# A change to a kernel

A Trainium2 kernel in raw Bass. Each change is traced through the code before it is run; then its result is given, and at the end why.

## The inputs

From the reference program:

~~~python
kernel_name = 'mk_decoder_postln_d1_seqx_r8_ba56e5'
~~~

The reference program's inputs, by name, type and shape:

~~~text
x: float32 [16, 128, 128]
ctx_1024: float32 [16, 128, 128]
L0_attn_W_in: float32 [512, 128]
L0_attn_b_in: float32 [512]
L0_attn_conv_w: float32 [256, 1, 3]
L0_attn_conv_b: float32 [256]
L0_attn_W_x: float32 [96, 256]
L0_attn_W_dt: float32 [256, 64]
L0_attn_b_dt: float32 [256]
L0_attn_A_log: float32 [256, 16]
L0_attn_W_out: float32 [128, 256]
L0_attn_b_out: float32 [128]
L0_xattn_Wq: float32 [128, 128]
L0_xattn_Wk: float32 [128, 128]
L0_xattn_Wv: float32 [128, 128]
L0_xattn_Wo: float32 [128, 128]
L0_ffn_w1: float32 [128, 512]
L0_ffn_b1: float32 [512]
L0_ffn_w2: float32 [512, 128]
L0_ffn_b2: float32 [128]
~~~

## The kernel

This version passes the check below. Parts that the changes do not touch are left out, as marked.

~~~python
from contextlib import ExitStack
import concourse.bass as bass
from concourse import mybir
ALU = mybir.AluOpType
ACT = mybir.ActivationFunctionType
AX = mybir.AxisListType
F32 = mybir.dt.float32
BF16 = mybir.dt.bfloat16
PER_PAIR = {
    "xT_loaded": 16, "xtok_loaded": 16, "ctxT_loaded": 16, "out_stored": 16,
    "xc_psum": 1, "xc_sb": 2, "conv_a": 2, "conv_b": 2, "conv_done": 2, "u_ready": 1,
    "res_psum": 1, "res_biased": 1, "gate_ready": 1,
    "xp_psum": 1, "dlt_sb": 1, "bc_sb": 1, "z_psum": 1, "z_used": 4, "e_ready": 1, "w_ready": 1,
    "lnw_ready": 1, "corr_ready": 1, "log1p_ready": 1, "delta_part": 1, "delta_ready": 1, "du_ready": 1,
    "duT_psum": 1, "duT_sb": 1,
    "decay_ready": 32, "diag_ready": 8, "dbu_psum": 16, "state_ready": 16, "stateT_psum": 16, "y_acc": 32,
    "y_summed": 1, "y_gated": 1, "yT_psum": 1, "yT_sb": 1, "xbias_ready": 1, "proj_psum": 1,
    "sum1_ready": 1, "stats1": 2, "carried1": 1, "moments1": 2, "lnvar1": 1, "rguess1": 1, "newton1": 2, "rstd1": 1, "x1_ready": 2,
    "x1T_psum": 1, "x1T_sb": 1, "kv_psum": 1, "kT_sb": 1, "v_sb": 1, "q_psum": 1, "q_sb": 1,
    "kbd_ready": 8, "scores_psum": 8, "max_ready": 8, "nmax_ready": 8, "prob_ready": 32,
    "probT_psum": 8, "probT_sb": 8, "pv_psum": 8, "rsum_ready": 1, "ctx_ready": 1,
    "ctxv_psum": 1, "ctxv_sb": 1, "oproj_psum": 1,
# ... lines 23 to 28 left out
def decoder_kernel(nc, x, xT, ctxT, WinT, bin_conv, bin_gate, conv_w, conv_b, WxT, WdtT, b_dt, A_log, WoutT,
                   b_out, WqT, WkT, WvT, WoT, w1, b1, w2, b2, ident_in, mask_in, headmask_in, out):
    NB, L, D = x.shape
    P = 128
    NBLK = 2
    DI = NBLK * P
    NST = A_log.shape[2]
    RANK = WdtT.shape[0]
    CHUNK = 32
    PB = 2
    T = PB * L
    NP = NB // PB
    NG = NST // 4
    UNITS = NG * PB
    H, HD = 16, 8
    HG = H // 4
    NF = w1.shape[1] // P
    SCALE = float(HD) ** -0.5
    EPS = 1e-5
    FIX = 256.0
    RND = 1.5 * 2.0 ** 23
    KNOT = 64.0
    RND_KNOT = RND * KNOT
    assert L == P and D == P and DI == 256 and NP % 2 == 0
    with ExitStack() as ctx:
        def sb(name, shape, dt=F32):
            return ctx.enter_context(nc.sbuf_tensor(name, shape, dt))
        def bank(name):
            return ctx.enter_context(nc.psum_tensor(name, [P, 512], F32))
        S = {n: ctx.enter_context(nc.semaphore(n)) for n in PER_PAIR}
        weights_loaded = ctx.enter_context(nc.semaphore("weights_loaded"))
        consts_ready = ctx.enter_context(nc.semaphore("consts_ready"))
        zeros_ready = ctx.enter_context(nc.semaphore("zeros_ready"))
        aexp_ready = ctx.enter_context(nc.semaphore("aexp_ready"))
        def due(name, i, count):
            return i * PER_PAIR[name] + count
        def known(i):
            return isinstance(i, int)
# ... lines 67 to 77 left out
        Wout_sb = sb("Wout_sb", [P, NBLK, D])
        bout_sb = sb("bout_sb", [P, D])
        Wq_sb = sb("Wq_sb", [P, D])
        Wk_sb = sb("Wk_sb", [P, D])
        Wv_sb = sb("Wv_sb", [P, D])
        Wo_sb = sb("Wo_sb", [P, D])
# ... lines 84 to 89 left out
        ident = sb("ident", [P, P])
# ... lines 91 to 101 left out
        xbias = sb("xbias", [P, PB, D])
        ctxT_sb = sb("ctxT_sb", [P, T])
# ... lines 104 to 109 left out
        gate = [sb(f"gate{k}", [P, PB, DI]) for k in range(2)]
        dlt_sb = sb("dlt_sb", [RANK, T])
        bc = [sb(f"bc{k}", [P, PB, 2 * NST]) for k in range(2)]
# ... lines 113 to 119 left out
        delta = [sb(f"delta{k}", [P, NBLK, T]) for k in range(2)]
        du = sb("du", [P, NBLK, T])
        duT = [sb(f"duT{k}", [P, PB, DI]) for k in range(2)]
        decay = sb("decay", [P, NBLK, NG, PB, 4, L])
        diag = [sb(f"diag{k}", [P, 4, L]) for k in range(2)]
# ... lines 125 to 128 left out
        yT_sb = sb("yT_sb", [P, NBLK, T])
        sum1, sum2, sum3 = (sb(f"sum{k}", [P, PB, D]) for k in (1, 2, 3))
        x1, x2, x3 = (sb(f"x{k}", [P, PB, D]) for k in (1, 2, 3))
# ... lines 132 to 136 left out
        rstd = {k: sb(f"rstd_{k}", [P, PB]) for k in (1, 2, 3)}
        x1T_sb = sb("x1T_sb", [P, T])
        kT_sb = sb("kT_sb", [P, T])
        q_sb = sb("q_sb", [P, T])
        kbd = sb("kbd", [P, PB, H, L])
        vaug = sb("vaug", [P, PB, H, HD + 1])
        smax = sb("smax", [P, 8, 4])
        nmax = sb("nmax", [P, 8, 4])
        prob = [sb(f"prob{k}", [P, 4, L]) for k in range(2)]
        probT = [sb(f"probT{k}", [P, 4, L]) for k in range(2)]
        rsum = sb("rsum", [P, PB, H])
        ctxv = sb("ctxv", [P, PB, H, HD])
        ctxvT = sb("ctxvT", [P, T])
        x2T_sb = sb("x2T_sb", [P, T])
# ... lines 151 to 157 left out
        hq = sb("hq", [P, NF, T])
        fo = sb("fo", [P, PB, D])
        fr = sb("fr", [P, PB, D])
        DB = bank("DB")
        HT = [bank("HT0"), bank("HT1")]
        PM = bank("PM")
        SC = [bank("SC0"), bank("SC1")]
        PT = bank("PT")
        PO = bank("PO")
        loads = [
            (Win_sb[:], WinT), (bconv_in[:], bin_conv), (bgate_in[:], bin_gate.partition_broadcast(P)),
            (cw_sb[:], conv_w), (cb_sb[:], conv_b), (Wx_sb[:], WxT), (Wdt_sb[:], WdtT), (bdt_sb[:], b_dt),
# ... lines 170 to 174 left out
        ALL_WEIGHTS = 16 * len(loads)
        CONSTS = 5
        ZEROS = 7
        x_pairs = x.rearrange("(g b) t c -> g t b c", b=PB)
        out_pairs = out.rearrange("(g b) t c -> g t b c", b=PB)
        SLOTS = 3 * UNITS
        ATT = [37 + j + j // 3 for j in range(8)]
        def plan(*steps):
            slots = {}
            for place, name, arg in steps:
                slots.setdefault(place % SLOTS, []).append((place // SLOTS, name, arg))
            return slots
        def run(eng, steps, unit, do):
            def turn(i, par):
                for n in range(UNITS):
                    for part in range(3):
                        if not known(i) or 0 <= i < NP:
                            unit(i, par, n, part)
                        for lag, name, arg in steps.get(3 * n + part, []):
                            if not known(i) or 0 <= i - lag < NP:
                                do(name, arg, i - lag, (par + lag) % 2)
            for i in (-1, 0, 1, 2):
                turn(i, i % 2)
            with eng.Fori(0, (NP - 4) // 2) as g:
                turn(2 * g + 3, 1)
                turn(2 * g + 4, 0)
            for i in (NP - 1, NP, NP + 1):
                turn(i, i % 2)
        block = ctx.enter_context(nc.Block())
        @block.sync
        def _(sp):
            def load_xT(i):
                if not known(i) or i > 0:
                    sp.wait_ge(S["res_psum"], due("res_psum", i - 1, 1))
                sp.dma_start(xT_sb[:].rearrange("p (g t) -> p g t", g=1),
                             xT[:, bass.ds(i, 1), :]).then_inc(S["xT_loaded"], 16)
            def load_xtok(i):
                if not known(i) or i > 0:
                    sp.wait_ge(S["xbias_ready"], due("xbias_ready", i - 1, 1))
                sp.dma_start(xtok[:].rearrange("p (g b) c -> p g b c", g=1),
                             x_pairs[bass.ds(i, 1)].rearrange("g t b c -> t g b c")).then_inc(S["xtok_loaded"], 16)
            def load_ctxT(i):
                if not known(i) or i > 0:
                    sp.wait_ge(S["kv_psum"], due("kv_psum", i - 1, 1))
                sp.dma_start(ctxT_sb[:].rearrange("p (g t) -> p g t", g=1),
                             ctxT[:, bass.ds(i, 1), :]).then_inc(S["ctxT_loaded"], 16)
            def store(i):
                sp.wait_ge(S["x3_ready"], due("x3_ready", i, 2))
                sp.dma_start(out_pairs[bass.ds(i, 1)].rearrange("g t b c -> t g b c"),
                             x3[:].rearrange("p (g b) c -> p g b c", g=1)).then_inc(S["out_stored"], 16)
            def turn(i):
                if not known(i) or i + 2 < NP:
                    load_xT(i + 2)
                if not known(i) or 0 < i < NP:
                    load_xtok(i)
                    load_ctxT(i)
                if not known(i) or i >= 2:
                    store(i - 2)
            load_xT(0)
            for dst, src in loads:
                sp.dma_start(dst, src).then_inc(weights_loaded, 16)
            load_xtok(0)
            load_ctxT(0)
            for i in (-1, 0, 1, 2):
                turn(i)
            with sp.Fori(3, NP - 2) as i:
                turn(i)
            for i in range(NP - 2, NP + 2):
                turn(i)
            sp.wait_ge(S["out_stored"], 16 * NP)
        @block.tensor
        def _(pe):
# ... lines 247 to 249 left out
            def input_terms(i, par, n, db):
                pe.wait_ge(S["duT_sb"], due("duT_sb", i, 1))
                pe.wait_ge(S["diag_ready"], due("diag_ready", i, n + 1))
                if n > 0 or db > 0:
                    pe.wait_ge(S["state_ready"], due("state_ready", i, 2 * n + db))
                elif not known(i) or i > 0:
                    pe.wait_ge(S["state_ready"], due("state_ready", i - 1, 16))
                mm(DB[:], duT[par][:, n % PB, db * P:(db + 1) * P], diag[n % 2][:].rearrange("p a t -> p (a t)"),
                   start=True, stop=True).then_inc(S["dbu_psum"], 1)
            def transpose_states(i, n):
                pe.wait_ge(S["state_ready"], due("state_ready", i, 2 * n + 2))
                for k in range(2):
                    if n > 0:
                        pe.wait_ge(S["y_acc"], due("y_acc", i, 4 * (n - 1) + 2 * k + 2))
                    elif not known(i) or i > 0:
                        pe.wait_ge(S["y_acc"], due("y_acc", i - 1, 28 + 2 * k + 2))
                    for m in range(2):
                        for db in range(NBLK):
                            last = pe.transpose(HT[k][:, (2 * m + db) * P:(2 * m + db + 1) * P],
                                                state[n % 2][:, db, 2 * k + m, :], ident[:])
                    last.then_inc(S["stateT_psum"], 1)
            def unit(i, par, n, part):
                if part == 0:
                    input_terms(i, par, n, 1)
                elif part == 1 and n + 1 < UNITS:
                    input_terms(i, par, n + 1, 0)
                elif part == 2:
                    transpose_states(i, n)
            def do(step, arg, i, par):
                if step == "terms":
                    input_terms(i, par, 0, 0)
                if step == "xc":
                    pe.wait_ge(S["xT_loaded"], due("xT_loaded", i, 16))
                    if not known(i) or i >= 4:
                        pe.wait_ge(S["ffn_biased"], due("ffn_biased", i - 4, 1))
                    elif i >= 1:
                        pe.wait_ge(S["duT_sb"], due("duT_sb", i - 1, 1))
# ... lines 287 to 290 left out
                if step == "res":
                    pe.wait_ge(S["xc_sb"], due("xc_sb", i, 2))
                    for b in range(PB):
                        last = mm(PM[:, b * DI:(b + 1) * DI], xT_sb[:, b * L:(b + 1) * L], Win_sb[:, DI:2 * DI],
                                  start=True, stop=True)
                    last.then_inc(S["res_psum"], 1)
                if step == "xp":
                    pe.wait_ge(S["u_ready"], due("u_ready", i, 1))
                    pe.wait_ge(S["res_biased"], due("res_biased", i, 1))
                    for db in range(NBLK):
                        mm(PM[0:RANK, 0:T], Wx_sb[:, db, 0:RANK], u_sb[:, db, :], start=(db == 0), stop=(db == 1))
                    for b in range(PB):
# ... lines 303 to 312 left out
                    last.then_inc(S["z_psum"], 1)
                if step == "duT":
                    pe.wait_ge(S["du_ready"], due("du_ready", i, 1))
                    pe.wait_ge(S["z_used"], due("z_used", i, 4))
                    for b in range(PB):
                        for db in range(NBLK):
                            last = pe.transpose(PM[:, (2 * b + db) * P:(2 * b + db + 1) * P],
                                                du[:, db, b * L:(b + 1) * L], ident[:])
                    last.then_inc(S["duT_psum"], 1)
                if step == "yT":
                    pe.wait_ge(S["y_gated"], due("y_gated", i, 1))
                    if not known(i) or i > 0:
                        pe.wait_ge(S["probT_sb"], due("probT_sb", i - 1, 8))
                    for db in range(NBLK):
                        for b in range(PB):
                            last = pe.transpose(PT[:, (2 * db + b) * P:(2 * db + b + 1) * P],
                                                yg[:, b, db * P:(db + 1) * P], ident[:])
                    last.then_inc(S["yT_psum"], 1)
                if step == "proj":
                    pe.wait_ge(S["yT_sb"], due("yT_sb", i, 1))
                    for b in range(PB):
                        for db in range(NBLK):
                            last = mm(PT[:, b * D:(b + 1) * D], yT_sb[:, db, b * L:(b + 1) * L], Wout_sb[:, db, :],
                                      start=(db == 0), stop=(db == 1))
                    last.then_inc(S["proj_psum"], 1)
                if step == "kv":
                    pe.wait_ge(S["ctxT_loaded"], due("ctxT_loaded", i, 16))
                    pe.wait_ge(S["sum1_ready"], due("sum1_ready", i, 1))
                    mm(PT[:, 0:T], Wk_sb[:], ctxT_sb[:], start=True, stop=True)
                    for b in range(PB):
                        last = mm(PT[:, T + b * D:T + (b + 1) * D], ctxT_sb[:, b * L:(b + 1) * L], Wv_sb[:],
                                  start=True, stop=True)
                    last.then_inc(S["kv_psum"], 1)
                if step == "x1T":
                    pe.wait_ge(S["x1_ready"], due("x1_ready", i, 2))
                    pe.wait_ge(S["kT_sb"], due("kT_sb", i, 1))
                    pe.wait_ge(S["v_sb"], due("v_sb", i, 1))
                    for b in range(PB):
                        last = pe.transpose(PT[:, b * L:(b + 1) * L], x1[:, b, :], ident[:])
                    last.then_inc(S["x1T_psum"], 1)
                if step == "q":
                    pe.wait_ge(S["x1T_sb"], due("x1T_sb", i, 1))
                    mm(PT[:, 0:T], Wq_sb[:], x1T_sb[:], start=True, stop=True).then_inc(S["q_psum"], 1)
                if step == "scores":
                    j, (b, hg) = arg, divmod(arg, HG)
                    pe.wait_ge(S["q_sb"], due("q_sb", i, 1))
                    pe.wait_ge(S["kbd_ready"], due("kbd_ready", i, j + 1))
                    if j >= 2:
                        pe.wait_ge(S["prob_ready"], due("prob_ready", i, 4 * (j - 1)))
                    elif not known(i) or i > 0:
                        pe.wait_ge(S["h_scaled"], due("h_scaled", i - 1, 2 * j + 2))
                    mm(SC[j % 2][:], q_sb[:, b * L:(b + 1) * L],
# ... lines 365 to 368 left out
                if step == "probT":
                    j = arg
                    pe.wait_ge(S["prob_ready"], due("prob_ready", i, 4 * j + 4))
                    if j > 0:
                        pe.wait_ge(S["probT_sb"], due("probT_sb", i, j))
                    for h in range(4):
                        last = pe.transpose(PT[:, h * L:(h + 1) * L], prob[j % 2][:, h, :], ident[:])
                    last.then_inc(S["probT_psum"], 1)
                if step == "pv":
                    j, (b, hg) = arg, divmod(arg, HG)
                    pe.wait_ge(S["probT_sb"], due("probT_sb", i, j + 1))
                    if j == 0 and (not known(i) or i > 0):
                        pe.wait_ge(S["x2T_sb"], due("x2T_sb", i - 1, 1))
                    for h in range(4):
                        c = (b * H + 4 * hg + h) * (HD + 1)
                        last = mm(PO[:, c:c + HD + 1], probT[j % 2][:, h, :], vaug[:, b, 4 * hg + h, :],
                                  start=True, stop=True)
                    last.then_inc(S["pv_psum"], 1)
                if step == "ctxvT":
                    pe.wait_ge(S["ctx_ready"], due("ctx_ready", i, 1))
                    for b in range(PB):
                        last = pe.transpose(PO[:, b * L:(b + 1) * L], ctxv[:, b].rearrange("p h e -> p (h e)"), ident[:])
                    last.then_inc(S["ctxv_psum"], 1)
                if step == "oproj":
                    pe.wait_ge(S["ctxv_sb"], due("ctxv_sb", i, 1))
                    for b in range(PB):
                        last = mm(PO[:, b * D:(b + 1) * D], ctxvT[:, b * L:(b + 1) * L], Wo_sb[:], start=True, stop=True)
                    last.then_inc(S["oproj_psum"], 1)
                if step == "x2T":
                    pe.wait_ge(S["x2_ready"], due("x2_ready", i, 2))
                    for b in range(PB):
                        last = pe.transpose(PO[:, b * L:(b + 1) * L], x2[:, b, :], ident[:])
                    last.then_inc(S["x2T_psum"], 1)
                if step == "hidden":
                    k = arg
                    pe.wait_ge(S["x2T_sb"], due("x2T_sb", i, 1))
                    pe.wait_ge(S["prob_ready"], due("prob_ready", i, 28 + 4 * k))
                    for m in range(2):
                        f = 2 * k + m
                        last = mm(SC[k][:, m * T:(m + 1) * T], w1_sb[:, f * P:(f + 1) * P], x2T_sb[:],
                                  start=True, stop=True)
                    last.then_inc(S["h_psum"], 1)
                if step == "down":
                    b = arg
                    pe.wait_ge(S["hq_ready"], due("hq_ready", i, 1))
                    if not known(i) or i + 3 < NP:
                        pe.wait_ge(S["duT_sb"], due("duT_sb", i + 3, 1))
                    else:
                        pe.wait_ge(S["ffn_biased"], due("ffn_biased", i - 1, 1))
                    for f in range(NF):
                        last = mm(PM[:, b * D:(b + 1) * D], hq[:, f, b * L:(b + 1) * L], w2_sb[:, f, :],
                                  start=(f == 0), stop=(f == NF - 1))
                    last.then_inc(S["ffn_psum"], 1)
            run(pe, plan(
                (-24, "xc", 0), (-22, "res", 0), (-18, "xp", 0), (-16, "z", 0), (-8, "duT", 0), (-2, "terms", 0),
                (27, "yT", 0), (29, "proj", 0), (31, "kv", 0), (33, "x1T", 0), (35, "q", 0),
                *[(ATT[j], "scores", j) for j in range(8)],
                *[(ATT[j] + 2, "probT", j) for j in range(8)],
                *[(ATT[j] + 3, "pv", j) for j in range(8)],
                (51, "ctxvT", 0), (53, "oproj", 0), (57, "x2T", 0), (59, "hidden", 0), (60, "hidden", 1),
                (66, "down", 0), (67, "down", 1)), unit, do)
        @block.scalar
        def _(act):
            fn = act.activation
            EXP_LN = "natural_log_exp_and_others"
# ... lines 434 to 438 left out
            def rstd_guess(k, i):
                act.wait_ge(S[f"moments{k}"], due(f"moments{k}", i, 2))
                fn(lnvar[k][:], moments[k][:, :, 1], ACT.Ln, bias=eps_b[:, 0:1]).then_inc(S[f"lnvar{k}"], 1)
                act.wait_ge(S[f"lnvar{k}"], due(f"lnvar{k}", i, 1))
                fn(rguess[k][:], lnvar[k][:], ACT.Exp, scale=-0.5).then_inc(S[f"rguess{k}"], 1)
            def do(step, arg, i, par):
# ... lines 445 to 487 left out
                if step == "ln":
                    act.wait_ge(S["w_ready"], due("w_ready", i, 1))
                    fn(lw[:], wz[:], ACT.Ln).then_inc(S["lnw_ready"], 1)
                if step == "duT":
                    act.wait_ge(S["duT_psum"], due("duT_psum", i, 1))
                    fn(duT[par][:].rearrange("p b c -> p (b c)"), PM[:], ACT.Copy).then_inc(S["duT_sb"], 1)
                if step == "yT":
                    act.wait_ge(S["yT_psum"], due("yT_psum", i, 1))
                    fn(yT_sb[:].rearrange("p a t -> p (a t)"), PT[:], ACT.Copy).then_inc(S["yT_sb"], 1)
                if step == "rstd":
                    rstd_guess(arg, i)
                if step == "kv":
                    act.wait_ge(S["kv_psum"], due("kv_psum", i, 1))
                    fn(kT_sb[:], PT[:, 0:T], ACT.Copy).then_inc(S["kT_sb"], 1)
                    fn(vaug[:, :, :, 0:HD], PT[:, T:2 * T].rearrange("p (b h e) -> p b h e", b=PB, h=H),
                       ACT.Copy).then_inc(S["v_sb"], 1)
                if step == "x1T":
                    act.wait_ge(S["x1T_psum"], due("x1T_psum", i, 1))
                    fn(x1T_sb[:], PT[:, 0:T], ACT.Copy).then_inc(S["x1T_sb"], 1)
                if step == "q":
                    act.wait_ge(S["q_psum"], due("q_psum", i, 1))
                    fn(q_sb[:], PT[:, 0:T], ACT.Copy).then_inc(S["q_sb"], 1)
                if step == "prob":
                    j = arg
                    act.wait_ge(S["nmax_ready"], due("nmax_ready", i, j + 1))
                    for h in range(4):
                        fn(prob[j % 2][:, h, :], SC[j % 2][:, h * L:(h + 1) * L], ACT.Exp, bias=nmax[:, j, h:h + 1],
                           scale=SCALE).then_inc(S["prob_ready"], 1)
                if step == "probT":
                    j = arg
                    act.wait_ge(S["probT_psum"], due("probT_psum", i, j + 1))
                    if j >= 2:
                        act.wait_ge(S["pv_psum"], due("pv_psum", i, j - 1))
                    fn(probT[j % 2][:].rearrange("p h q -> p (h q)"), PT[:], ACT.Copy).then_inc(S["probT_sb"], 1)
                if step == "ctxvT":
                    act.wait_ge(S["ctxv_psum"], due("ctxv_psum", i, 1))
                    fn(ctxvT[:], PO[:, 0:T], ACT.Copy).then_inc(S["ctxv_sb"], 1)
                if step == "x2T":
                    act.wait_ge(S["x2T_psum"], due("x2T_psum", i, 1))
                    fn(x2T_sb[:], PO[:, 0:T], ACT.Copy).then_inc(S["x2T_sb"], 1)
                if step == "hidden":
                    k = arg
                    act.wait_ge(S["h_psum"], due("h_psum", i, k + 1))
# ... lines 531 to 534 left out
                if step == "gelu":
                    act.wait_ge(S["h_knot"], due("h_knot", i, 1))
                    fn(ga[:], hk[:], ACT.Gelu, bias=g_lo[:, 0:1], scale=1.0 / FIX).then_inc(S["gelu_lo"], 1)
                    fn(gb[:], hk[:], ACT.Gelu, bias=g_hi[:, 0:1], scale=1.0 / FIX).then_inc(S["gelu_hi"], 1)
                    act.preload_act_table_set(EXP_LN)
            run(act, plan(
                *[(6 * (ng - 1) + 3 * db + half, "decay", (ng, db, half))
                  for ng in range(NG) for db in range(NBLK) for half in range(2)],
                (-23, "xc_sb", 0), (-20, "silu", 0), (-17, "dlt", 0), (-15, "softplus", 0), (-13, "ln", 0),
                (-7, "duT", 0),
                (28, "yT", 0), (31, "rstd", 1), (32, "kv", 0), (34, "x1T", 0), (36, "q", 0),
                *[(ATT[j] + 1, "prob", j) for j in range(8)],
                *[(ATT[j] + 2, "probT", j) for j in range(8)],
                (52, "ctxvT", 0), (55, "rstd", 2), (58, "x2T", 0), (60, "hidden", 0), (61, "hidden", 1),
                (62, "gelu", 0), (69, "rstd", 3)), lambda *a: None, do)
        @block.gpsimd
        def _(gp):
            gp.memset(xcs[:], 0.0).then_inc(zeros_ready, 1)
            gp.memset(decay[:], 0.0).then_inc(zeros_ready, 1)
            gp.memset(vaug[:], 1.0).then_inc(zeros_ready, 1)
            gp.memset(eps_b[:], EPS).then_inc(zeros_ready, 1)
            gp.memset(ones_b[:], 1.0).then_inc(zeros_ready, 1)
# ... lines 557 to 560 left out
            def do(step, arg, i, par):
# ... lines 562 to 599 left out
                if step == "kbd":
                    b, hg = divmod(arg, HG)
                    gp.wait_ge(S["kT_sb"], due("kT_sb", i, 1))
                    gp.tensor_tensor(kbd[:, b, 4 * hg:4 * hg + 4, :],
                                     kT_sb[:, b * L:(b + 1) * L].unsqueeze(1).to_broadcast([P, 4, L]),
                                     hmask[:, 4 * hg:4 * hg + 4].unsqueeze(2).to_broadcast([P, 4, L]),
                                     ALU.mult).then_inc(S["kbd_ready"], 1)
            run(gp, plan(
                (-14, "softplus", 0), (-12, "delta", 0),
                *[(3 * n - 4, "diag", n) for n in range(UNITS)],
                (24, "xbias", 0), *[(33 + j, "kbd", j) for j in range(8)]), lambda *a: None, do)
        @block.vector
        def _(ve):
            tt, ts, stt = ve.tensor_tensor, ve.tensor_scalar, ve.scalar_tensor_tensor
            ve.wait_ge(weights_loaded, ALL_WEIGHTS)
            ts(b1s_sb[:], b1_sb[:], FIX, None, ALU.mult).then_inc(consts_ready, 1)
            ts(b2s_sb[:], b2_sb[:], FIX, None, ALU.mult).then_inc(consts_ready, 1)
            ve.tensor_copy(ident_h[:], ident[:]).then_inc(consts_ready, 1)
            ve.tensor_copy(mask_h[:], mask_f[:]).then_inc(consts_ready, 1)
            ve.wait_ge(aexp_ready, 1)
# ... lines 620 to 622 left out
            def moments_of(k, i, src):
                for b in range(PB):
                    ve.bn_stats(stats[k][:, b, :], src[:, b, :]).then_inc(S[f"stats{k}"], 1)
                ve.wait_ge(S[f"stats{k}"], due(f"stats{k}", i, 2))
                ve.memset(wait_carrier[:], 0.0).then_inc(S[f"carried{k}"], 1)
                for b in range(PB):
                    ve.bn_aggr(moments[k][:, b, :], stats[k][:, b, :]).then_inc(S[f"moments{k}"], 1)
# ... lines 630 to 642 left out
            def scan(i, n, db):
                ng, b = divmod(n, PB)
                ve.wait_ge(S["decay_ready"], due("decay_ready", i, 8 * ng + 4 * db + 4))
                if n >= 2:
                    ve.wait_ge(S["stateT_psum"], due("stateT_psum", i, 2 * (n - 2) + 2))
                elif not known(i) or i > 0:
                    ve.wait_ge(S["stateT_psum"], due("stateT_psum", i - 1, 2 * (n + 6) + 2))
                ve.wait_ge(S["dbu_psum"], due("dbu_psum", i, 2 * n + db + 1))
                ve.tensor_tensor_scan(state[n % 2][:, db].rearrange("p a t -> p (a t)"),
                                      decay[:, db, ng, b].rearrange("p a t -> p (a t)"), DB[:], 0.0,
                                      ALU.mult, ALU.add).then_inc(S["state_ready"], 1)
            def accumulate(i, par, n):
                ng, b = divmod(n, PB)
                for m in range(4):
                    ve.wait_ge(S["stateT_psum"], due("stateT_psum", i, 2 * n + m // 2 + 1))
                    src = HT[m // 2][:, (m % 2) * DI:(m % 2 + 1) * DI]
                    c = bc[par][:, b, NST + 4 * ng + m:NST + 4 * ng + m + 1]
                    dst = yacc[:, b, m % 2, :]
                    if ng == 0 and m < 2:
                        ts(dst, src, c, None, ALU.mult).then_inc(S["y_acc"], 1)
                    else:
                        ve.wait_ge(S["y_acc"], due("y_acc", i, 4 * n + m - 1 if m >= 2 else 4 * (n - 2) + m + 3))
                        stt(dst, src, c, dst, ALU.mult, ALU.add).then_inc(S["y_acc"], 1)
            def unit(i, par, n, part):
                if part < 2:
                    scan(i, n, part)
                elif n >= 1:
                    accumulate(i, par, n - 1)
            def do(step, arg, i, par):
# ... lines 672 to 693 left out
                if step == "gate":
                    accumulate(i, par, UNITS - 1)
                    ve.wait_ge(S["y_acc"], due("y_acc", i, 32))
                    tt(ysum[:], yacc[:, :, 0, :], yacc[:, :, 1, :], ALU.add).then_inc(S["y_summed"], 1)
                    ve.wait_ge(S["y_summed"], due("y_summed", i, 1))
                    ve.wait_ge(S["gate_ready"], due("gate_ready", i, 1))
                    tt(yg[:], ysum[:], gate[par][:], ALU.mult).then_inc(S["y_gated"], 1)
                if step == "sum1":
                    ve.wait_ge(S["proj_psum"], due("proj_psum", i, 1))
                    ve.wait_ge(S["xbias_ready"], due("xbias_ready", i, 1))
                    tt(sum1[:].rearrange("p b c -> p (b c)"), PT[:, 0:PB * D], xbias[:].rearrange("p b c -> p (b c)"),
                       ALU.add).then_inc(S["sum1_ready"], 1)
                    ve.wait_ge(S["sum1_ready"], due("sum1_ready", i, 1))
                    moments_of(1, i, sum1)
                if step == "x1":
                    normalise(1, i, sum1, x1)
                if step == "max":
# ... lines 711 to 714 left out
                    ve.wait_ge(S["max_ready"], due("max_ready", i, j + 1))
                    ts(nmax[:, j, :], smax[:, j, :], -SCALE, None, ALU.mult).then_inc(S["nmax_ready"], 1)
                if step == "ctxv":
                    ve.wait_ge(S["pv_psum"], due("pv_psum", i, 8))
                    o = PO[:, 0:PB * H * (HD + 1)].rearrange("p (b h e) -> p b h e", b=PB, h=H)
                    ve.reciprocal(rsum[:], o[:, :, :, HD]).then_inc(S["rsum_ready"], 1)
                    ve.wait_ge(S["rsum_ready"], due("rsum_ready", i, 1))
                    tt(ctxv[:], o[:, :, :, 0:HD], rsum[:].unsqueeze(3).to_broadcast([P, PB, H, HD]),
                       ALU.mult).then_inc(S["ctx_ready"], 1)
                if step == "sum2":
                    ve.wait_ge(S["oproj_psum"], due("oproj_psum", i, 1))
                    tt(sum2[:].rearrange("p b c -> p (b c)"), PO[:, 0:PB * D], x1[:].rearrange("p b c -> p (b c)"),
                       ALU.add).then_inc(S["sum2_ready"], 1)
                    ve.wait_ge(S["sum2_ready"], due("sum2_ready", i, 1))
                    moments_of(2, i, sum2)
                if step == "x2":
# ... lines 731 to 764 left out
                        ve.wait_ge(S["out_stored"], due("out_stored", i - 1, 16))
                    normalise(3, i, sum3, x3)
            run(ve, plan(
                (-22, "conv", 0), (-20, "res", 0), (-17, "bc", 0),
                (26, "gate", 0), (30, "sum1", 0), (32, "x1", 0),
                *[(ATT[j] + 1, "max", j) for j in range(8)],
                (50, "ctxv", 0), (54, "sum2", 0), (56, "x2", 0),
                (61, "knots", 0), (62, "frac", 0), (64, "slope", 0), (65, "interp", 0), (65, "hq", 0),
                (68, "sum3", 0), (70, "x3", 0)), unit, do)
def kernel(**inputs):
    import numpy as np
# ... lines 776 to 779 left out
    P = 128
    def cols(v):
        return v.reshape((v.shape[0] // P, P) + v.shape[1:]).swapaxes(0, 1)
    x, c = g["x"], g["ctx_1024"]
    NB, L, D = x.shape
    H, HD = 16, 8
# ... lines 786 to 814 left out
    for name, a in arrays.items():
        a = np.ascontiguousarray(a)
        feed[f"in_{name}"] = a
        args.append(nc.dram_tensor(f"in_{name}", a.shape, _mybir.dt.from_np(a.dtype), kind="ExternalInput").ap())
    out = nc.dram_tensor("out_x", x.shape, _mybir.dt.float32, kind="ExternalOutput").ap()
# ... lines 820 to 823 left out
~~~

## The check

Each version is built for the chip and then run in the instruction-level simulator with its race detector on. The run must end, and the outputs must be finite and agree with the reference within bounds. A version can fail by a data race, a semaphore race, a deadlock, NaN or inf, wrong values, a read of memory that it has not written, or a refusal by the build. The simulator fills memory that was never written with NaN and refuses most reads of bytes that still belong to an earlier tile. The race detector takes semaphore waits and drains, with what follows from them, as order. Queue order serves between TensorE's matmuls and transposes, except in the row-tile case below; on another engine it does not order a compute instruction's write after an earlier compute instruction's read, whatever the distance. It also counts as data races, when nothing orders them, two engines on one PSUM bank and 32-partition quadrant, reads included; two matmuls from different row tiles of one tiling mode into one bank and quadrant; and two Pool instructions in which different Q7 cores both read or both write the same 16 partitions, the cores being counted from each operand's start partition. A wait on an engine's compute instruction covers its earlier compute instructions. Most reads of SBUF or PSUM bytes last written under another tensor's name are refused, padding included.

## Change 1, to the kernel above

~~~diff
--- before.py
+++ after.py
@@ -158,12 +158,11 @@
         hq = sb("hq", [P, NF, T])
         fo = sb("fo", [P, PB, D])
         fr = sb("fr", [P, PB, D])
-        DB = bank("DB")
+        DB = [bank("DB0"), bank("DB1")]
         HT = [bank("HT0"), bank("HT1")]
+        SC = [bank("SC0"), bank("SC1")]
+        PX = bank("PX")
         PM = bank("PM")
-        SC = [bank("SC0"), bank("SC1")]
-        PT = bank("PT")
-        PO = bank("PO")
         loads = [
             (Win_sb[:], WinT), (bconv_in[:], bin_conv), (bgate_in[:], bin_gate.partition_broadcast(P)),
             (cw_sb[:], conv_w), (cb_sb[:], conv_b), (Wx_sb[:], WxT), (Wdt_sb[:], WdtT), (bdt_sb[:], b_dt),
@@ -178,7 +177,7 @@
         x_pairs = x.rearrange("(g b) t c -> g t b c", b=PB)
         out_pairs = out.rearrange("(g b) t c -> g t b c", b=PB)
         SLOTS = 3 * UNITS
-        ATT = [37 + j + j // 3 for j in range(8)]
+        ATT = [38 + j + j // 3 for j in range(8)]
         def plan(*steps):
             slots = {}
             for place, name, arg in steps:
@@ -250,11 +249,11 @@
             def input_terms(i, par, n, db):
                 pe.wait_ge(S["duT_sb"], due("duT_sb", i, 1))
                 pe.wait_ge(S["diag_ready"], due("diag_ready", i, n + 1))
-                if n > 0 or db > 0:
-                    pe.wait_ge(S["state_ready"], due("state_ready", i, 2 * n + db))
+                if n > 0:
+                    pe.wait_ge(S["state_ready"], due("state_ready", i, 2 * (n - 1) + db + 1))
                 elif not known(i) or i > 0:
-                    pe.wait_ge(S["state_ready"], due("state_ready", i - 1, 16))
-                mm(DB[:], duT[par][:, n % PB, db * P:(db + 1) * P], diag[n % 2][:].rearrange("p a t -> p (a t)"),
+                    pe.wait_ge(S["state_ready"], due("state_ready", i - 1, 14 + db + 1))
+                mm(DB[db][:], duT[par][:, n % PB, db * P:(db + 1) * P], diag[n % 2][:].rearrange("p a t -> p (a t)"),
                    start=True, stop=True).then_inc(S["dbu_psum"], 1)
             def transpose_states(i, n):
                 pe.wait_ge(S["state_ready"], due("state_ready", i, 2 * n + 2))
@@ -269,15 +268,13 @@
                                                 state[n % 2][:, db, 2 * k + m, :], ident[:])
                     last.then_inc(S["stateT_psum"], 1)
             def unit(i, par, n, part):
-                if part == 0:
-                    input_terms(i, par, n, 1)
-                elif part == 1 and n + 1 < UNITS:
-                    input_terms(i, par, n + 1, 0)
+                if part < 2 and n + 1 < UNITS:
+                    input_terms(i, par, n + 1, part)
                 elif part == 2:
                     transpose_states(i, n)
             def do(step, arg, i, par):
                 if step == "terms":
-                    input_terms(i, par, 0, 0)
+                    input_terms(i, par, 0, arg)
                 if step == "xc":
                     pe.wait_ge(S["xT_loaded"], due("xT_loaded", i, 16))
                     if not known(i) or i >= 4:
@@ -296,7 +293,10 @@
                     last.then_inc(S["res_psum"], 1)
                 if step == "xp":
                     pe.wait_ge(S["u_ready"], due("u_ready", i, 1))
-                    pe.wait_ge(S["res_biased"], due("res_biased", i, 1))
+                    if not known(i) or i >= 3:
+                        pe.wait_ge(S["sum2_ready"], due("sum2_ready", i - 3, 1))
+                    else:
+                        pe.wait_ge(S["res_biased"], due("res_biased", i, 1))
                     for db in range(NBLK):
                         mm(PM[0:RANK, 0:T], Wx_sb[:, db, 0:RANK], u_sb[:, db, :], start=(db == 0), stop=(db == 1))
                     for b in range(PB):
@@ -313,7 +313,10 @@
                     last.then_inc(S["z_psum"], 1)
                 if step == "duT":
                     pe.wait_ge(S["du_ready"], due("du_ready", i, 1))
-                    pe.wait_ge(S["z_used"], due("z_used", i, 4))
+                    if not known(i) or i >= 3:
+                        pe.wait_ge(S["x2T_sb"], due("x2T_sb", i - 3, 1))
+                    else:
+                        pe.wait_ge(S["z_used"], due("z_used", i, 4))
                     for b in range(PB):
                         for db in range(NBLK):
                             last = pe.transpose(PM[:, (2 * b + db) * P:(2 * b + db + 1) * P],
@@ -322,25 +325,25 @@
                 if step == "yT":
                     pe.wait_ge(S["y_gated"], due("y_gated", i, 1))
                     if not known(i) or i > 0:
-                        pe.wait_ge(S["probT_sb"], due("probT_sb", i - 1, 8))
+                        pe.wait_ge(S["ctx_ready"], due("ctx_ready", i - 1, 1))
                     for db in range(NBLK):
                         for b in range(PB):
-                            last = pe.transpose(PT[:, (2 * db + b) * P:(2 * db + b + 1) * P],
+                            last = pe.transpose(PX[:, (2 * db + b) * P:(2 * db + b + 1) * P],
                                                 yg[:, b, db * P:(db + 1) * P], ident[:])
                     last.then_inc(S["yT_psum"], 1)
                 if step == "proj":
                     pe.wait_ge(S["yT_sb"], due("yT_sb", i, 1))
                     for b in range(PB):
                         for db in range(NBLK):
-                            last = mm(PT[:, b * D:(b + 1) * D], yT_sb[:, db, b * L:(b + 1) * L], Wout_sb[:, db, :],
+                            last = mm(PX[:, b * D:(b + 1) * D], yT_sb[:, db, b * L:(b + 1) * L], Wout_sb[:, db, :],
                                       start=(db == 0), stop=(db == 1))
                     last.then_inc(S["proj_psum"], 1)
                 if step == "kv":
                     pe.wait_ge(S["ctxT_loaded"], due("ctxT_loaded", i, 16))
                     pe.wait_ge(S["sum1_ready"], due("sum1_ready", i, 1))
-                    mm(PT[:, 0:T], Wk_sb[:], ctxT_sb[:], start=True, stop=True)
+                    mm(PX[:, 0:T], Wk_sb[:], ctxT_sb[:], start=True, stop=True)
                     for b in range(PB):
-                        last = mm(PT[:, T + b * D:T + (b + 1) * D], ctxT_sb[:, b * L:(b + 1) * L], Wv_sb[:],
+                        last = mm(PX[:, T + b * D:T + (b + 1) * D], ctxT_sb[:, b * L:(b + 1) * L], Wv_sb[:],
                                   start=True, stop=True)
                     last.then_inc(S["kv_psum"], 1)
                 if step == "x1T":
@@ -348,17 +351,17 @@
                     pe.wait_ge(S["kT_sb"], due("kT_sb", i, 1))
                     pe.wait_ge(S["v_sb"], due("v_sb", i, 1))
                     for b in range(PB):
-                        last = pe.transpose(PT[:, b * L:(b + 1) * L], x1[:, b, :], ident[:])
+                        last = pe.transpose(PX[:, b * L:(b + 1) * L], x1[:, b, :], ident[:])
                     last.then_inc(S["x1T_psum"], 1)
                 if step == "q":
                     pe.wait_ge(S["x1T_sb"], due("x1T_sb", i, 1))
-                    mm(PT[:, 0:T], Wq_sb[:], x1T_sb[:], start=True, stop=True).then_inc(S["q_psum"], 1)
+                    mm(PX[:, 0:T], Wq_sb[:], x1T_sb[:], start=True, stop=True).then_inc(S["q_psum"], 1)
                 if step == "scores":
                     j, (b, hg) = arg, divmod(arg, HG)
                     pe.wait_ge(S["q_sb"], due("q_sb", i, 1))
                     pe.wait_ge(S["kbd_ready"], due("kbd_ready", i, j + 1))
                     if j >= 2:
-                        pe.wait_ge(S["prob_ready"], due("prob_ready", i, 4 * (j - 1)))
+                        pe.wait_ge(S["probT_sb"], due("probT_sb", i, j - 1))
                     elif not known(i) or i > 0:
                         pe.wait_ge(S["h_scaled"], due("h_scaled", i - 1, 2 * j + 2))
                     mm(SC[j % 2][:], q_sb[:, b * L:(b + 1) * L],
@@ -369,40 +372,42 @@
                 if step == "probT":
                     j = arg
                     pe.wait_ge(S["prob_ready"], due("prob_ready", i, 4 * j + 4))
-                    if j > 0:
-                        pe.wait_ge(S["probT_sb"], due("probT_sb", i, j))
                     for h in range(4):
-                        last = pe.transpose(PT[:, h * L:(h + 1) * L], prob[j % 2][:, h, :], ident[:])
+                        last = pe.transpose(SC[j % 2][:, h * L:(h + 1) * L], prob[j % 2][:, h, :], ident[:])
                     last.then_inc(S["probT_psum"], 1)
                 if step == "pv":
                     j, (b, hg) = arg, divmod(arg, HG)
                     pe.wait_ge(S["probT_sb"], due("probT_sb", i, j + 1))
-                    if j == 0 and (not known(i) or i > 0):
-                        pe.wait_ge(S["x2T_sb"], due("x2T_sb", i - 1, 1))
                     for h in range(4):
                         c = (b * H + 4 * hg + h) * (HD + 1)
-                        last = mm(PO[:, c:c + HD + 1], probT[j % 2][:, h, :], vaug[:, b, 4 * hg + h, :],
+                        last = mm(PX[:, c:c + HD + 1], probT[j % 2][:, h, :], vaug[:, b, 4 * hg + h, :],
                                   start=True, stop=True)
                     last.then_inc(S["pv_psum"], 1)
                 if step == "ctxvT":
                     pe.wait_ge(S["ctx_ready"], due("ctx_ready", i, 1))
+                    if not known(i) or i + 3 < NP:
+                        pe.wait_ge(S["res_biased"], due("res_biased", i + 3, 1))
+                    else:
+                        pe.wait_ge(S["ffn_biased"], due("ffn_biased", i - 1, 1))
                     for b in range(PB):
-                        last = pe.transpose(PO[:, b * L:(b + 1) * L], ctxv[:, b].rearrange("p h e -> p (h e)"), ident[:])
+                        last = pe.transpose(PM[:, b * L:(b + 1) * L], ctxv[:, b].rearrange("p h e -> p (h e)"), ident[:])
                     last.then_inc(S["ctxv_psum"], 1)
                 if step == "oproj":
                     pe.wait_ge(S["ctxv_sb"], due("ctxv_sb", i, 1))
                     for b in range(PB):
-                        last = mm(PO[:, b * D:(b + 1) * D], ctxvT[:, b * L:(b + 1) * L], Wo_sb[:], start=True, stop=True)
+                        last = mm(PM[:, b * D:(b + 1) * D], ctxvT[:, b * L:(b + 1) * L], Wo_sb[:], start=True, stop=True)
                     last.then_inc(S["oproj_psum"], 1)
                 if step == "x2T":
                     pe.wait_ge(S["x2_ready"], due("x2_ready", i, 2))
+                    if not known(i) or i + 3 < NP:
+                        pe.wait_ge(S["z_used"], due("z_used", i + 3, 4))
                     for b in range(PB):
-                        last = pe.transpose(PO[:, b * L:(b + 1) * L], x2[:, b, :], ident[:])
+                        last = pe.transpose(PM[:, b * L:(b + 1) * L], x2[:, b, :], ident[:])
                     last.then_inc(S["x2T_psum"], 1)
                 if step == "hidden":
                     k = arg
                     pe.wait_ge(S["x2T_sb"], due("x2T_sb", i, 1))
-                    pe.wait_ge(S["prob_ready"], due("prob_ready", i, 28 + 4 * k))
+                    pe.wait_ge(S["probT_sb"], due("probT_sb", i, 7 + k))
                     for m in range(2):
                         f = 2 * k + m
                         last = mm(SC[k][:, m * T:(m + 1) * T], w1_sb[:, f * P:(f + 1) * P], x2T_sb[:],
@@ -413,19 +418,18 @@
                     pe.wait_ge(S["hq_ready"], due("hq_ready", i, 1))
                     if not known(i) or i + 3 < NP:
                         pe.wait_ge(S["duT_sb"], due("duT_sb", i + 3, 1))
-                    else:
-                        pe.wait_ge(S["ffn_biased"], due("ffn_biased", i - 1, 1))
                     for f in range(NF):
                         last = mm(PM[:, b * D:(b + 1) * D], hq[:, f, b * L:(b + 1) * L], w2_sb[:, f, :],
                                   start=(f == 0), stop=(f == NF - 1))
                     last.then_inc(S["ffn_psum"], 1)
             run(pe, plan(
-                (-24, "xc", 0), (-22, "res", 0), (-18, "xp", 0), (-16, "z", 0), (-8, "duT", 0), (-2, "terms", 0),
-                (27, "yT", 0), (29, "proj", 0), (31, "kv", 0), (33, "x1T", 0), (35, "q", 0),
+                (-24, "xc", 0), (-22, "res", 0), (-17, "xp", 0), (-15, "z", 0), (-8, "duT", 0),
+                (-3, "terms", 0), (-2, "terms", 1),
+                (28, "yT", 0), (30, "proj", 0), (32, "kv", 0), (34, "x1T", 0), (36, "q", 0),
                 *[(ATT[j], "scores", j) for j in range(8)],
                 *[(ATT[j] + 2, "probT", j) for j in range(8)],
                 *[(ATT[j] + 3, "pv", j) for j in range(8)],
-                (51, "ctxvT", 0), (53, "oproj", 0), (57, "x2T", 0), (59, "hidden", 0), (60, "hidden", 1),
+                (52, "ctxvT", 0), (54, "oproj", 0), (58, "x2T", 0), (60, "hidden", 0), (61, "hidden", 1),
                 (66, "down", 0), (67, "down", 1)), unit, do)
         @block.scalar
         def _(act):
@@ -493,20 +497,20 @@
                     fn(duT[par][:].rearrange("p b c -> p (b c)"), PM[:], ACT.Copy).then_inc(S["duT_sb"], 1)
                 if step == "yT":
                     act.wait_ge(S["yT_psum"], due("yT_psum", i, 1))
-                    fn(yT_sb[:].rearrange("p a t -> p (a t)"), PT[:], ACT.Copy).then_inc(S["yT_sb"], 1)
+                    fn(yT_sb[:].rearrange("p a t -> p (a t)"), PX[:], ACT.Copy).then_inc(S["yT_sb"], 1)
                 if step == "rstd":
                     rstd_guess(arg, i)
                 if step == "kv":
                     act.wait_ge(S["kv_psum"], due("kv_psum", i, 1))
-                    fn(kT_sb[:], PT[:, 0:T], ACT.Copy).then_inc(S["kT_sb"], 1)
-                    fn(vaug[:, :, :, 0:HD], PT[:, T:2 * T].rearrange("p (b h e) -> p b h e", b=PB, h=H),
+                    fn(kT_sb[:], PX[:, 0:T], ACT.Copy).then_inc(S["kT_sb"], 1)
+                    fn(vaug[:, :, :, 0:HD], PX[:, T:2 * T].rearrange("p (b h e) -> p b h e", b=PB, h=H),
                        ACT.Copy).then_inc(S["v_sb"], 1)
                 if step == "x1T":
                     act.wait_ge(S["x1T_psum"], due("x1T_psum", i, 1))
-                    fn(x1T_sb[:], PT[:, 0:T], ACT.Copy).then_inc(S["x1T_sb"], 1)
+                    fn(x1T_sb[:], PX[:, 0:T], ACT.Copy).then_inc(S["x1T_sb"], 1)
                 if step == "q":
                     act.wait_ge(S["q_psum"], due("q_psum", i, 1))
-                    fn(q_sb[:], PT[:, 0:T], ACT.Copy).then_inc(S["q_sb"], 1)
+                    fn(q_sb[:], PX[:, 0:T], ACT.Copy).then_inc(S["q_sb"], 1)
                 if step == "prob":
                     j = arg
                     act.wait_ge(S["nmax_ready"], due("nmax_ready", i, j + 1))
@@ -518,13 +522,13 @@
                     act.wait_ge(S["probT_psum"], due("probT_psum", i, j + 1))
                     if j >= 2:
                         act.wait_ge(S["pv_psum"], due("pv_psum", i, j - 1))
-                    fn(probT[j % 2][:].rearrange("p h q -> p (h q)"), PT[:], ACT.Copy).then_inc(S["probT_sb"], 1)
+                    fn(probT[j % 2][:].rearrange("p h q -> p (h q)"), SC[j % 2][:], ACT.Copy).then_inc(S["probT_sb"], 1)
                 if step == "ctxvT":
                     act.wait_ge(S["ctxv_psum"], due("ctxv_psum", i, 1))
-                    fn(ctxvT[:], PO[:, 0:T], ACT.Copy).then_inc(S["ctxv_sb"], 1)
+                    fn(ctxvT[:], PM[:, 0:T], ACT.Copy).then_inc(S["ctxv_sb"], 1)
                 if step == "x2T":
                     act.wait_ge(S["x2T_psum"], due("x2T_psum", i, 1))
-                    fn(x2T_sb[:], PO[:, 0:T], ACT.Copy).then_inc(S["x2T_sb"], 1)
+                    fn(x2T_sb[:], PM[:, 0:T], ACT.Copy).then_inc(S["x2T_sb"], 1)
                 if step == "hidden":
                     k = arg
                     act.wait_ge(S["h_psum"], due("h_psum", i, k + 1))
@@ -540,13 +544,13 @@
             run(act, plan(
                 *[(6 * (ng - 1) + 3 * db + half, "decay", (ng, db, half))
                   for ng in range(NG) for db in range(NBLK) for half in range(2)],
-                (-23, "xc_sb", 0), (-20, "silu", 0), (-17, "dlt", 0), (-15, "softplus", 0), (-13, "ln", 0),
+                (-23, "xc_sb", 0), (-20, "silu", 0), (-16, "dlt", 0), (-14, "softplus", 0), (-12, "ln", 0),
                 (-7, "duT", 0),
-                (28, "yT", 0), (31, "rstd", 1), (32, "kv", 0), (34, "x1T", 0), (36, "q", 0),
+                (29, "yT", 0), (32, "rstd", 1), (33, "kv", 0), (35, "x1T", 0), (37, "q", 0),
                 *[(ATT[j] + 1, "prob", j) for j in range(8)],
                 *[(ATT[j] + 2, "probT", j) for j in range(8)],
-                (52, "ctxvT", 0), (55, "rstd", 2), (58, "x2T", 0), (60, "hidden", 0), (61, "hidden", 1),
-                (62, "gelu", 0), (69, "rstd", 3)), lambda *a: None, do)
+                (53, "ctxvT", 0), (56, "rstd", 2), (59, "x2T", 0), (61, "hidden", 0), (62, "hidden", 1),
+                (63, "gelu", 0), (69, "rstd", 3)), lambda *a: None, do)
         @block.gpsimd
         def _(gp):
             gp.memset(xcs[:], 0.0).then_inc(zeros_ready, 1)
@@ -605,9 +609,9 @@
                                      hmask[:, 4 * hg:4 * hg + 4].unsqueeze(2).to_broadcast([P, 4, L]),
                                      ALU.mult).then_inc(S["kbd_ready"], 1)
             run(gp, plan(
-                (-14, "softplus", 0), (-12, "delta", 0),
-                *[(3 * n - 4, "diag", n) for n in range(UNITS)],
-                (24, "xbias", 0), *[(33 + j, "kbd", j) for j in range(8)]), lambda *a: None, do)
+                (-13, "softplus", 0), (-11, "delta", 0),
+                *[(3 * n - 5, "diag", n) for n in range(UNITS)],
+                (24, "xbias", 0), *[(34 + j, "kbd", j) for j in range(8)]), lambda *a: None, do)
         @block.vector
         def _(ve):
             tt, ts, stt = ve.tensor_tensor, ve.tensor_scalar, ve.scalar_tensor_tensor
@@ -649,7 +653,7 @@
                     ve.wait_ge(S["stateT_psum"], due("stateT_psum", i - 1, 2 * (n + 6) + 2))
                 ve.wait_ge(S["dbu_psum"], due("dbu_psum", i, 2 * n + db + 1))
                 ve.tensor_tensor_scan(state[n % 2][:, db].rearrange("p a t -> p (a t)"),
-                                      decay[:, db, ng, b].rearrange("p a t -> p (a t)"), DB[:], 0.0,
+                                      decay[:, db, ng, b].rearrange("p a t -> p (a t)"), DB[db][:], 0.0,
                                       ALU.mult, ALU.add).then_inc(S["state_ready"], 1)
             def accumulate(i, par, n):
                 ng, b = divmod(n, PB)
@@ -701,7 +705,7 @@
                 if step == "sum1":
                     ve.wait_ge(S["proj_psum"], due("proj_psum", i, 1))
                     ve.wait_ge(S["xbias_ready"], due("xbias_ready", i, 1))
-                    tt(sum1[:].rearrange("p b c -> p (b c)"), PT[:, 0:PB * D], xbias[:].rearrange("p b c -> p (b c)"),
+                    tt(sum1[:].rearrange("p b c -> p (b c)"), PX[:, 0:PB * D], xbias[:].rearrange("p b c -> p (b c)"),
                        ALU.add).then_inc(S["sum1_ready"], 1)
                     ve.wait_ge(S["sum1_ready"], due("sum1_ready", i, 1))
                     moments_of(1, i, sum1)
@@ -716,14 +720,14 @@
                     ts(nmax[:, j, :], smax[:, j, :], -SCALE, None, ALU.mult).then_inc(S["nmax_ready"], 1)
                 if step == "ctxv":
                     ve.wait_ge(S["pv_psum"], due("pv_psum", i, 8))
-                    o = PO[:, 0:PB * H * (HD + 1)].rearrange("p (b h e) -> p b h e", b=PB, h=H)
+                    o = PX[:, 0:PB * H * (HD + 1)].rearrange("p (b h e) -> p b h e", b=PB, h=H)
                     ve.reciprocal(rsum[:], o[:, :, :, HD]).then_inc(S["rsum_ready"], 1)
                     ve.wait_ge(S["rsum_ready"], due("rsum_ready", i, 1))
                     tt(ctxv[:], o[:, :, :, 0:HD], rsum[:].unsqueeze(3).to_broadcast([P, PB, H, HD]),
                        ALU.mult).then_inc(S["ctx_ready"], 1)
                 if step == "sum2":
                     ve.wait_ge(S["oproj_psum"], due("oproj_psum", i, 1))
-                    tt(sum2[:].rearrange("p b c -> p (b c)"), PO[:, 0:PB * D], x1[:].rearrange("p b c -> p (b c)"),
+                    tt(sum2[:].rearrange("p b c -> p (b c)"), PM[:, 0:PB * D], x1[:].rearrange("p b c -> p (b c)"),
                        ALU.add).then_inc(S["sum2_ready"], 1)
                     ve.wait_ge(S["sum2_ready"], due("sum2_ready", i, 1))
                     moments_of(2, i, sum2)
@@ -765,11 +769,11 @@
                         ve.wait_ge(S["out_stored"], due("out_stored", i - 1, 16))
                     normalise(3, i, sum3, x3)
             run(ve, plan(
-                (-22, "conv", 0), (-20, "res", 0), (-17, "bc", 0),
-                (26, "gate", 0), (30, "sum1", 0), (32, "x1", 0),
+                (-22, "conv", 0), (-21, "res", 0), (-16, "bc", 0),
+                (26, "gate", 0), (31, "sum1", 0), (33, "x1", 0),
                 *[(ATT[j] + 1, "max", j) for j in range(8)],
-                (50, "ctxv", 0), (54, "sum2", 0), (56, "x2", 0),
-                (61, "knots", 0), (62, "frac", 0), (64, "slope", 0), (65, "interp", 0), (65, "hq", 0),
+                (51, "ctxv", 0), (55, "sum2", 0), (57, "x2", 0),
+                (62, "knots", 0), (63, "frac", 0), (64, "slope", 0), (65, "interp", 0), (65, "hq", 0),
                 (68, "sum3", 0), (70, "x3", 0)), unit, do)
 def kernel(**inputs):
     import numpy as np
~~~

### Trace

**Step 1. Hunks in order.**
- Banks: DB becomes DB0 and DB1. PT and PO go, PX arrives, and PM and SC0/SC1 stay.
- `ATT` moves from 37 to 38 plus j + j//3.
- `input_terms`: bank per db, with new `state_ready` counts. `unit` issues both halves of n+1, and "terms" takes db.
- "xp", "duT": new waits on `sum2_ready` and `x2T_sb` of i-3.
- "yT", "proj", "kv", "x1T", "q", "pv": moved into PX. "yT" waits on `ctx_ready`.
- "scores": for j >= 2 it waits on `probT_sb` instead of `prob_ready`.
- "probT": the transposes write SC[j % 2], and their own `probT_sb` wait is removed.
- "ctxvT", "oproj", "x2T": moved into PM, with new waits. "hidden" waits on `probT_sb` 7+k, and "down" loses its else branch.
- Plans of all four engines: places shift by about one slot.
- Scalar and vector readers follow the renamed banks.

**Step 2. Sizes.** `PER_PAIR` gives `diag_ready` 8 and `state_ready` 16, so UNITS = 8, NG = 4 and SLOTS = 24. The banks are DB0, DB1, HT0, HT1, SC0, SC1, PX and PM, eight of 2 KiB. The Trainium skill's PSUM page gives eight banks per partition, so they fit exactly.

**Step 3. DB banks.** Does `input_terms(n, db)` overwrite a bank still being scanned? For n > 0 it waits for `2 * (n - 1) + db + 1`, which is the scan of (n-1, db), the last reader of DB[db]. For n = 0 it waits for 15 or 16 of the previous pair, the scans of (7, 0) and (7, 1). The issue order stays (n,0), (n,1): units at slots 3n-3 and 3n-2, and terms at slots 21 and 22, where `n + 1 < UNITS` is false for n = 7. The `dbu_psum` count 2n+db+1 therefore still names the right matmul. The cross-engine loop also resolves: the scan of (n, 0) at vector slot 3n needs a matmul issued at 3n-3. Diag n comes at 3n-5 on Pool, ahead of its first use at 3n-3. This place closes.

**Step 4. PM sharing.** Relative to pair i, the tensor order is xc -24, res -22, ctxvT(i-3) -20, oproj -18, xp -17, z -15, x2T(i-3) -14, duT -8, and down(i-3) -6 and -5.
- ctxvT waits on `res_biased` of i, whose vector step sits at -21.
- oproj waits on `ctxv_sb`, and xp on `sum2_ready`, the read of oproj's result.
- x2T waits on `z_used` 4; duT waits on `x2T_sb`; down waits on `duT_sb`.
- xc of the next pair waits on `ffn_biased` of i-3.

For the last three pairs, ctxvT takes `ffn_biased` of i-1, whose down was issued a turn earlier. The readers inside z and res are left out, but the old code overwrote PM after these same counts (xp after `res_biased` and `u_ready`, duT after `z_used` and `du_ready`). No conflict shows in the printed lines.

**Step 5. PX sharing.** yT waits for `ctx_ready` of the previous pair, the end of both vector reads of the pv columns. proj waits on `yT_sb`, kv on `sum1_ready`, x1T on `kT_sb` and `v_sb`, and q on `x1T_sb`. The first pv waits for `probT_sb` 1, which follows the scores and so `q_sb`, the last read of q in PX. The chain is closed.

**Step 6. SC contents.** probT(j) overwrites the scores in SC[j % 2] after `prob_ready` 4j+4. The four exponentials have then read the bank, and the max came before them through `nmax_ready`. The scalar copy reads the transposes after `probT_psum` j+1. scores(j) must then wait for copy j-2, and the count j-1 on `probT_sb` is the right one for the data. Is that copy reachable at that place in the tensor queue?

**Step 7. Places of the attention steps.** `38 + j + j // 3` gives ATT = 38, 39, 40, 42, 43, 44, 46, 47.
- scores: 38, 39, 40, ...
- probT at ATT[j] + 2: 40, 41, 42, ...
- pv at ATT[j] + 3: 41, 42, 43, ...

scores(2) and probT(0) both land at place 40, which is slot 16 with lag 1, for the same pair. `plan` fills a slot with `slots.setdefault(place % SLOTS, []).append(...)` in argument order. The tensor plan lists `*[(ATT[j], "scores", j) for j in range(8)]` before `*[(ATT[j] + 2, "probT", j) for j in range(8)]`. `run` walks that list in order, so scores(2) is traced first.

**Step 8. Values for pair 0.** These steps run in turn 1. At slots 14 and 15 scores(0) and scores(1) are issued; prob(0) can complete on the scalar engine. At slot 16 scores(2) comes to `pe.wait_ge(S["probT_sb"], due("probT_sb", i, j - 1))`, which is 0 * 8 + 1 = 1. `probT_sb` is still 0. The only printed increment is the scalar copy, which first does `act.wait_ge(S["probT_psum"], due("probT_psum", i, j + 1))` = 1. That count is raised only by `last.then_inc(S["probT_psum"], 1)` in probT(0), which sits behind the blocked wait in the same tensor stream.

Could something else raise it? `probT_sb` has `PER_PAIR` 8, matched by the eight scalar copies. The omitted tensor lines 365 to 368 finish the scores matmul and follow the wait in any case.

The old wait here was `prob_ready` 4, satisfied by prob(0) alone without any later tensor step. The same listing order was harmless then.

**Step 9. Could the sequencer pass over the wait?** The skill's TensorE page allows LDWEIGHTS to be pulled ahead of in-flight matmuls, while MATMULs keep program order. A transpose is a MATMUL, and the blocked wait stands before it, so probT(0) cannot start. The tensor engine stops at scores(2). The scalar engine then stops at probT(0), and the others drain their ready work and stop.

**Step 10. Remaining places.** "hidden" waits for copies 7 and 8, the last ones of SC0 and SC1, which is consistent. Vector "res" at -21 now directly follows "gate" of pair i-2 at -22. Its waits are left out, so nothing is settled there; pair 2 would reach this near the end of turn 1's successors, beyond the stop in turn 1 at slot 16 for every engine tied to the tensor stream. "slope" stays at 64, one slot after gelu at 63, which is still in order.

**Step 11. Forecast.** The bank hand-overs examined are ordered. The stop at scores(2) of pair 0 is certain on every schedule, because the wait needs a step issued later on the same queue. No race is established before it. The version is expected to hang.

Verdict before the run: it deadlocks (chance of passing: 2 in 100).

### Result

The version deadlocked.

~~~text
DeadlockException: Deadlock detected!
simulate(): machine quiescent with 35 timeline(s) still parked — deadlock:
  core 0 I-2890: parked on SemWait { wait: SyncWait { sync_type: semaphore, id: 161, ant_name: Some("probT_psum"), wait_mode: sem_ge_imm, wait_value: Some(1), wait_reg: None }, receive_overhead_ns: 8 }
  core 0 I-4043: parked on SemWait { wait: SyncWait { sync_type: semaphore, id: 130, ant_name: Some("dbu_psum"), wait_mode: sem_ge_imm, wait_value: Some(32), wait_reg: None }, receive_overhead_ns: 35 }
  core 0 I-4695: parked on SemWait { wait: SyncWait { sync_type: semaphore, id: 157, ant_name: Some("scores_psum"), wait_mode: sem_ge_imm, wait_value: Some(3), wait_reg: None }, receive_overhead_ns: 7 }
[cut]
~~~

## Trying a fix

Step 8 of the trace found this fault, and step 7 its listing order. I-2890, parked on `probT_psum` 1, is the scalar copy; `scores_psum` 3 is the blocked scores(2), and `dbu_psum` 32 lies behind it. By the same places, scores(5) precedes probT(3) at 44. The message is cut.

~~~diff
--- before.py
+++ after.py
@@ -427,6 +427,6 @@
                 (-3, "terms", 0), (-2, "terms", 1),
                 (28, "yT", 0), (30, "proj", 0), (32, "kv", 0), (34, "x1T", 0), (36, "q", 0),
+                *[(ATT[j] + 2, "probT", j) for j in range(8)],
                 *[(ATT[j], "scores", j) for j in range(8)],
-                *[(ATT[j] + 2, "probT", j) for j in range(8)],
                 *[(ATT[j] + 3, "pv", j) for j in range(8)],
                 (52, "ctxvT", 0), (54, "oproj", 0), (58, "x2T", 0), (60, "hidden", 0), (61, "hidden", 1),
~~~

With probT listed first, places 40 and 44 issue probT(0) and probT(3) before scores(2) and scores(5). Their copies need only earlier scores, exponentials and, for copy 3, pv(1) at 42. The other scores waits on `probT_sb` name copies of transposes at earlier places. No count or bank use changes. The risk is a fault behind the stop, such as the shifted vector "res" or the left-out readers of PM. That risk seems small. Chance of passing: 86 in 100.

The patched version passed the check.

The pass confirms the cure: the tensor stream gets past scores(2) and scores(5), which shared the fault. No run settles a chip; the patched version was not run on one. All banks, counts and waits stay; only the tensor order of scores and probT inside places 40, 42, 44 and 46 changes. At 42 and 46 the pairs are scores(3) with probT(2) and scores(6) with probT(5), where neither order blocked: those scores wait on copies of probT(1) and probT(4), issued at places 41 and 45. The forecast's "need only earlier scores, exponentials" is short: "prob" also waits on `nmax_ready`. Tying `scores_psum` 3 to scores(2) guesses at left-out lines.

## Why change 1 failed

The deciding rule comes from the code: an engine cannot pass a wait whose increment depends on its own later instruction. The Trainium skill's TensorE page keeps MATMULs, transposes included, in program order, so a chip would hang too (not run). The earlier passing kernel had the same listing order, but its wait on `prob_ready` needed only the exponentials of an earlier scores step.

The trace in hindsight. Steps 7 and 8 decided it, and they hold.

Step 10 is false where it puts vector "res" of pair 2 "beyond the stop in turn 1 at slot 16": place -21 is slot 3 with lag -1, so pair 2 runs it in turn 1 at slot 3, before the stop. Vector "res" of pair 2, right after gate of pair 0 at slot 2, was therefore reachable. Its deciding lines are left out; the patched version keeps those vector places, so the check does not object.

Step 4 rested partly on left-out readers of PM; the pass shows no fault there under this check. Its "these same counts" is too wide: the new ctxvT and x2T do not wait on `u_ready` and `du_ready`, as the old xp and duT did. The patched version leaves the bank count and the waits of steps 2 to 6 unchanged.

To carry over. When a wait is switched to a count that depends on another step of the same engine, find the place of both steps and, where they share a slot, the order in which the plan lists them.
